# A change to a kernel

A Trainium2 kernel in raw Bass. Each change is traced through the code before it is run; then its result is given, and at the end why.

## The inputs

From the reference program:

~~~python
kernel_name = 'mk_gnn_preln_d4_gnn_r32_d9e126'
~~~

The reference program's inputs, by name, type and shape:

~~~text
x: float32 [3125, 16]
src: int32 [100000]
dst: int32 [100000]
edge_attr_16: float32 [100000, 16]
edge_type_8: int32 [100000]
edge_weight: float32 [100000]
L0_gnn_edge_emb: float32 [8, 256]
L0_gnn_w_ih: float32 [48, 16]
L0_gnn_w_hh: float32 [48, 16]
L0_gnn_b_ih: float32 [48]
L0_gnn_b_hh: float32 [48]
L1_gnn_W_msg: float32 [16, 256]
L1_gnn_b_msg: float32 [256]
L1_gnn_W_attn: float32 [16, 256]
L1_gnn_b_attn: float32 [256]
L2_gnn_w0: float32 [16, 128]
L2_gnn_b0: float32 [128]
L2_gnn_w1: float32 [128, 128]
L2_gnn_b1: float32 [128]
L2_gnn_w2: float32 [128, 128]
L2_gnn_b2: float32 [128]
L2_gnn_w3: float32 [128, 16]
L2_gnn_b3: float32 [16]
L3_gnn_W1: float32 [64, 32]
L3_gnn_b1: float32 [64]
L3_gnn_W2: float32 [16, 64]
L3_gnn_b2: float32 [16]
~~~

## The kernel

This version passes the check below. Parts that the changes do not touch are left out, as marked.

~~~python
from contextlib import ExitStack
import concourse.bass as bass
from concourse import mybir
ALU = mybir.AluOpType
ACT = mybir.ActivationFunctionType
AX = mybir.AxisListType
F32 = mybir.dt.float32
I32 = mybir.dt.int32
BF16 = mybir.dt.bfloat16
FP16 = mybir.dt.float16
P = 128
N, E, D = 3125, 100000, 16
NB = -(-N // P)
NP = NB * P
TAIL = N - (NB - 1) * P
EP, EC = P, 784
MAIN, REST = E // P, E % P
NX = NB + 1
NS = 8
SC = EC // NS
TB = 8
NT = -(-2 * ((E + NB * (2 * P - 1)) // (2 * P)) // (2 * TB)) * 2 * TB
SLOTS = NT * P
IT = NT // (2 * TB)
ONE, FIELDS, REC = 16, 17, 24
WGT, SRC, TIX, LO, SRCC, KEY, LOE, NF = range(8)
K17 = D + 1
COUNTED = "the tables are counted on chip from node indices and cut to the last block"
CENTRE = N // 2
FAR = -3.0e38
PARTS = [(0, 0), (1, 0), (2, 0), (0, 1), (1, 1), (0, 2)]
KP = len(PARTS) * K17
BT = 8
NT2 = -(-(E // P + NB * NB) // (2 * BT)) * 2 * BT
SLOTS2 = NT2 * P
WIDTH_SLOTS = 32
GROUPS = -(-NB // 4)
# ... lines 38 to 43 stand in the diff
    def sb(name, shape, dt=F32):
        return ctx.enter_context(nc.sbuf_tensor(f"{stage}_{name}", shape, dt))
    def ps(name, shape, dt=F32):
        return ctx.enter_context(nc.psum_tensor(f"{stage}_{name}", shape, dt))
    def sem(name):
        made = nc.alloc_semaphore(f"{stage}_{name}")
        ctx.callback(PAST.append, made)
        return made
    return sb, ps, sem
PAST = []
def renew_semaphores(nc):
    nc.clear_and_free_semaphores(list(PAST))
    PAST.clear()
    with nc.Block():
        pass
def record_keys(nc, a, m):
    with ExitStack() as ctx:
        sb, ps, sem = makers(nc, ctx, "rec")
        dst_i, src_i, typ_i, tmp_i = (sb(n, [EP, EC], I32) for n in ("dst_i", "src_i", "typ_i", "tmp_i"))
        tmp2_i = sb("tmp2_i", [EP, EC], I32)
        wgt = sb("wgt", [EP, EC])
        feat = sb("feat", [EP, EC * D // 4])
        rows = sb("rows", [SC, 2, 8, EP])
        turned = ps("turned", [SC, 2, 4, P])
        idx_in, feat_in, feat_free = sem("idx_in"), sem("feat_in"), sem("feat_free")
        keys, mid, rec = sem("keys"), sem("mid"), sem("rec")
        turned_s, rows_s, rows_out, consts = sem("turned_s"), sem("rows_s"), sem("rows_out"), sem("consts")
        hole = sb("hole", [P, 32 * REC])
        hole2 = sb("hole2", [P, 64, 2])
        holes_s, hole_s = sem("holes_s"), sem("hole_s")
        edges = m.edges[:, :].rearrange("p (c k) -> p c k", k=REC)
        feats = a["edge_attr_16"][0:MAIN * P, :].rearrange("(p c) d -> p (c d)", p=P)
        filled, tail_in = sem("filled"), sem("tail_in")
        block = ctx.enter_context(nc.Block())
        @block.sync
        def _(sp):
            for k, (to, name) in enumerate(((dst_i, "dst"), (src_i, "src"), (typ_i, "edge_type_8"), (wgt, "edge_weight"))):
                sp.dma_start(to[:, 0:MAIN], a[name][0:MAIN * P].rearrange("(p c) -> p c", p=P)).then_inc(idx_in, 16)
                sp.wait_ge(filled, k + 1)
                sp.dma_start(to[0:REST, MAIN:MAIN + 1], a[name][MAIN * P:E, None]).then_inc(idx_in, 16)
            q = EC * D // 4
            for c in range(4):
                if c:
                    sp.wait_ge(feat_free, c)
                n = min(q, MAIN * D - c * q)
                sp.dma_start(feat[:, 0:n], feats[:, c * q:c * q + n]).then_inc(feat_in, 16)
            sp.dma_start(feat[0:REST, n:n + D], a["edge_attr_16"][MAIN * P:E, :]).then_inc(tail_in, 16)
            sp.wait_ge(rows_s, 4)
            for k, dram in ((0, m.key_rows), (1, m.hi_rows)):
                sp.dma_start(dram.rearrange("(g t) p -> t g p", g=8), rows[:, k, :, :]).then_inc(rows_out, 16)
            sp.wait_ge(hole_s, 6)
            whole = m.slots.rearrange("(p c n) k -> p c (n k)", p=P, n=32)
            sp.dma_start(whole, hole[:, None, :].to_broadcast([P, NT // 32, 32 * REC])).then_inc(holes_s, 16)
            sp.dma_start(m.slots2[0:SLOTS2, :].rearrange("(p c n) k -> p c (n k)", p=P, n=64),
                         hole2[:, :, :].rearrange("p n k -> p (n k)")[:, None, :].to_broadcast([P, NT2 // 64, 128])).then_inc(holes_s, 16)
            sp.wait_ge(rows_out, 32)
            sp.wait_ge(holes_s, 32)
        @block.gpsimd
        def _(pool):
            pool.iota(m.iota_row[:, :], pattern=[[1, P]], base=0, channel_multiplier=0,
                      allow_small_or_imprecise_dtypes=True).then_inc(consts, 1)
            pool.iota(m.iota_col[:, :], pattern=[[0, 1]], base=0, channel_multiplier=1,
                      allow_small_or_imprecise_dtypes=True).then_inc(consts, 1)
            pool.iota(m.iota_tiles[:, :], pattern=[[1, NT]], base=0, channel_multiplier=0,
                      allow_small_or_imprecise_dtypes=True).then_inc(consts, 1)
            pool.memset(m.zero_row[:, :], 0.0).then_inc(consts, 1)
        @block.vector
        def _(dve):
            for to, value in ((dst_i, NB * P), (src_i, 0), (typ_i, 0), (wgt, 0.0)):
                nc.vector.memset(to[:, MAIN:EC], value).then_inc(filled, 1)
            dve.wait_ge(consts, 3)
            nc.vector.tensor_scalar(m.ident[:, :], m.iota_row[:, :], m.iota_col[:, 0:1], None, ALU.is_equal).then_inc(keys, 1)
            nc.vector.tensor_scalar(m.below[:, :], m.iota_row[:, :], m.iota_col[:, 0:1], None, ALU.is_lt).then_inc(keys, 1)
            nc.vector.tensor_scalar(m.above[:, :], m.iota_row[:, :], m.iota_col[:, 0:1], None, ALU.is_gt).then_inc(keys, 1)
            hv = hole[:, :].rearrange("p (n k) -> p n k", k=REC)
            nc.vector.memset(hole[:, :], 0.0).then_inc(hole_s, 1)
            dve.wait_ge(hole_s, 1)
            nc.vector.memset(hv[:, :, FIELDS + LO], -1.0).then_inc(hole_s, 1)
            nc.vector.memset(hv[:, :, FIELDS + KEY], -1.0).then_inc(hole_s, 1)
            nc.vector.memset(hv[:, :, FIELDS + SRCC], -3.0 * CENTRE).then_inc(hole_s, 1)
# ... lines 124 to 177 left out
def histogram(nc, m):
    with ExitStack() as ctx:
# ... lines 180 to 186 left out
        past, blk_f = sb("past", [NB, NT]), sb("blk_f", [1, NT])
# ... lines 188 to 190 left out
        block = ctx.enter_context(nc.Block())
# ... lines 192 to 195 left out
        def _(dve):
# ... lines 197 to 229 left out
            h = NT // 2
# ... lines 231 to 237 left out
        def _(pe):
# ... lines 239 to 255 left out
            h = NT // 2
# ... lines 257 to 259 left out
def rank_and_scatter(nc, m):
    with ExitStack() as ctx:
# ... lines 262 to 281 left out
        block = ctx.enter_context(nc.Block())
# ... lines 283 to 290 left out
        def _(dve):
# ... lines 292 to 301 left out
            def place(i, h):
# ... lines 303 to 322 left out
                nc.vector.scalar_tensor_tensor(row_i[:, h], pos[:, 2, :], float(NT), pos[:, 1, :], ALU.mult,
# ... lines 324 to 383 left out
def weights(nc, a, m):
    with ExitStack() as ctx:
# ... lines 386 to 389 left out
        block = ctx.enter_context(nc.Block())
# ... lines 391 to 452 left out
def bucket_table(nc, m):
    with ExitStack() as ctx:
# ... lines 455 to 461 left out
        block = ctx.enter_context(nc.Block())
# ... lines 463 to 510 left out
def adjacency(nc, m):
    total = NT2 // BT
    with ExitStack() as ctx:
# ... lines 514 to 525 left out
        block = ctx.enter_context(nc.Block())
# ... lines 527 to 614 left out
def normalise(nc, m, stage):
    with ExitStack() as ctx:
# ... lines 617 to 619 left out
        block = ctx.enter_context(nc.Block())
# ... lines 621 to 643 left out
def type_table(nc, m):
    with ExitStack() as ctx:
# ... lines 646 to 648 left out
        block = ctx.enter_context(nc.Block())
# ... lines 650 to 662 left out
    with ExitStack() as ctx:
# ... lines 664 to 666 left out
        block = ctx.enter_context(nc.Block())
# ... lines 668 to 696 left out
def middle(nc, m):
    part, groups, DEEP = NT // 8, NT // TB, 24
    turns, wide = NT // 32, 32 * NB
    with ExitStack() as ctx:
        sb, ps, sem = makers(nc, ctx, "mid")
        idx, ring = sb("idx", [P, NT], I32), sb("ring", [P, DEEP, TB, 2 * D])
# ... lines 703 to 706 left out
        src_i, hi_i, lo_i = (sb(n, [P, NT], I32) for n in ("src_i", "hi_i", "lo_i"))
        real, hi, hot, lo = sb("real", [P, NT]), sb("hi", [P, NT]), sb("hot", [P, NT, NB], BF16), sb("lo", [P, NT], BF16)
# ... lines 709 to 713 left out
        trash = sb("trash", [P, NT])
        pos = real
        rec2, row2, edge = sb("rec2", [P, NT, 2]), sb("row2", [P, NT], I32), sb("edge", [1, 2])
# ... lines 717 to 733 left out
        with ExitStack() as phase:
            seg_sb, _, _ = makers(nc, phase, "mids")
            rows, lows = seg_sb("rows", [part, 8, P]), seg_sb("lows", [part, 8, P], FP16)
            around = seg_sb("around", [P, 3, NT])
            ends_t, start, end = rows, around[:, 0, :], around[:, 2, :]
        block = ctx.enter_context(nc.Block())
# ... lines 740 to 747 left out
        def _(sp):
# ... lines 749 to 780 left out
            sp.dma_start(m.rec2_dram, rec2[:, :, :]).then_inc(kept, 16)
# ... lines 782 to 785 left out
        def _(pool):
            pool.iota(trash[:, :], pattern=[[1, NT]], base=SLOTS2, channel_multiplier=NT,
# ... lines 788 to 820 left out
        def _(dve):
# ... lines 822 to 847 left out
            for k in range(2):
                t = slice(k * NT // 2, (k + 1) * NT // 2)
                nc.vector.tensor_tensor(hot[:, t, :], hi[:, t][:, :, None].to_broadcast([P, NT // 2, NB]),
                                        m.iota_row[:, None, 1:NB + 1].to_broadcast([P, NT // 2, NB]),
                                        ALU.is_equal).then_inc(hot_all, 1)
            ends = rec2[:, :, :].bitcast(BF16)
            nc.vector.tensor_copy(ends[:, :, 0], lo_i[:, :]).then_inc(rec_s, 1)
            nc.vector.tensor_copy(ends[:, :, 1], low).then_inc(rec_s, 1)
            nc.vector.tensor_copy(rec2[:, :, 1], slot[:, :, WGT]).then_inc(rec_s, 1)
# ... lines 857 to 1003 left out
def gru(nc, m):
    with ExitStack() as ctx:
# ... lines 1006 to 1009 left out
        block = ctx.enter_context(nc.Block())
# ... lines 1011 to 1021 left out
    with ExitStack() as ctx:
# ... lines 1023 to 1027 left out
        block = ctx.enter_context(nc.Block())
# ... lines 1029 to 1071 left out
HT = NT // HB
# ... lines 1073 to 1117 left out
def attention_rows(nc, m):
    with ExitStack() as ctx:
# ... lines 1120 to 1123 left out
        block = ctx.enter_context(nc.Block())
# ... lines 1125 to 1141 left out
def segment_max(nc, m):
    with ExitStack() as ctx:
        sb, ps, sem = makers(nc, ctx, "mx")
        idx, ring = sb("idx", [P, NT], I32), sb("ring", [P, AHEAD, HB, W40])
# ... lines 1146 to 1155 left out
        block = ctx.enter_context(nc.Block())
# ... lines 1157 to 1237 left out
                pe.wait_ge(loaded[h], (q + 1) * 32)
                wait(pe, run_s, n)
                for c in range(2):
                    last = nc.tensor.matmul(net[:, c, :], m.w6[:, 256 + c * P:256 + (c + 1) * P], feat[:, h, :], start=True, stop=True)
                last.then_inc(net_s, 1)
            def turn(r):
                n, h = r.n, r.mod(2)
                if inside(n + 1):
                    sources(r.plus(1))
                    logits(r.plus(1))
                pe.wait_ge(run_s, n + 1)
                for k in range(2):
                    wait(pe, run_e_s, 2 * n + k - 1)
                    for j in range(2):
                        for c in range(2):
                            last = nc.tensor.transpose(back[k][:, j, c * P:(c + 1) * P],
                                                       run[:, h, c, (2 * k + j) * P:(2 * k + j + 1) * P], m.ident[:, :])
                    last.then_inc(back_s, 1)
                pe.wait_ge(hot_s, n + 1)
                wait(pe, kept, 2 * n)
                for k in range(2):
                    pe.wait_ge(run_e_s, 2 * n + k + 1)
                    for j in range(2):
                        last = nc.tensor.matmul(best[:, k, :], hot[:, h, 2 * k + j, :], run_e[:, h, 2 * k + j, :], start=j == 0,
                                                stop=j == 1, skip_group_check=True)
                last.then_inc(best_s, 1)
            start = Turn(0, 0, AHEAD)
            sources(start)
            logits(start)
            rounds(pe, HT, AHEAD, AHEAD, turn)
def split_top(nc, m):
    with ExitStack() as ctx:
        sb, ps, sem = makers(nc, ctx, "spt")
        step = sem("step")
        block = ctx.enter_context(nc.Block())
        @block.vector
        def _(dve):
            nc.vector.tensor_copy(m.top3[:, :, 0, :], m.top[:, :, :]).then_inc(step, 1)
            dve.wait_ge(step, 1)
            nc.vector.tensor_tensor(m.top[:, :, :], m.top[:, :, :], m.top3[:, :, 0, :], ALU.subtract).then_inc(step, 1)
            dve.wait_ge(step, 2)
            nc.vector.tensor_copy(m.top3[:, :, 1, :], m.top[:, :, :]).then_inc(step, 1)
            dve.wait_ge(step, 3)
            nc.vector.tensor_tensor(m.top3[:, :, 2, :], m.top[:, :, :], m.top3[:, :, 1, :], ALU.subtract).then_inc(step, 1)
def soft_sums(nc, m):
    turns, sets = NT // 2, 3
    period, last_ones = 12, (NT // 2) % 12
    with ExitStack() as ctx:
        sb, ps, sem = makers(nc, ctx, "sm")
        feat, low = sb("feat", [KP, 2, 512], BF16), sb("low", [P, 2, 512], FP16)
        hot_t, hot = sb("hot_t", [P, 2, 512], BF16), sb("hot", [P, 2, HB, P])
        both = sb("both", [P, 2, 2, 2, 256])
        rec2, row2 = m.rec2, m.row2
        nets = [ps(f"nets{k}", [P, 2, 2, 256]) for k in range(sets)]
        net_a, net_m = [n[:, 0] for n in nets], [n[:, 1] for n in nets]
        sums = [ps(f"sums{k}", [P, 512]) for k in range(2)]
        loaded = [sem("loaded0"), sem("loaded1")]
        names = ("hot_t_s", "hot_s", "net_s", "mult_s", "tops_s", "exp_s", "both_s", "sums_s", "kept", "cleared",
                 "order_in")
        (hot_t_s, hot_s, net_s, mult_s, tops_s, exp_s, both_s, sums_s, kept, cleared,
         order_in) = map(sem, names)
        block = ctx.enter_context(nc.Block())
        @block.sync
        def _(sp):
            low_rows = m.low_row.rearrange("(c n) -> c n", n=512)
            feats = m.feat_t.rearrange("k (c n) -> k c n", n=512)
            def load(q, h):
                n = 2 * q + h
                wait(sp, hot_t_s, n - 1)
                sp.dma_start(low[:, h], low_rows[bass.ds(n, 1)].to_broadcast([P, 512])).then_inc(loaded[h], 16)
                wait(sp, net_s, 2 * n - 2)
                sp.dma_start(feat[:, h], feats[:, bass.ds(n, 1), :].rearrange("k o n -> k (o n)")).then_inc(loaded[h], 16)
            load(0, 0)
            load(0, 1)
            sp.dma_start(rec2[:, :, :], m.rec2_dram).then_inc(order_in, 16)
            sp.dma_start(row2[:, :], m.row2_dram).then_inc(order_in, 16)
            with sp.Fori(0, HT // 2 - 1) as i:
                load(i + 1, 0)
                load(i + 1, 1)
        @block.gpsimd
# ... lines 1318 to 1323 stand in the diff
        def _(dve):
            def far_hot(r):
                h = r.mod(4) // 2
                dve.wait_ge(loaded[h], (r.div(4) + 1) * 32)
                wait(dve, tops_s, r.n - 2)
                nc.vector.tensor_scalar(hot_t[:, h], low[:, h], m.iota_col[:, 0:1], None, ALU.is_equal).then_inc(hot_t_s, 1)
            def spread_hot(r):
                wait(dve, sums_s, r.n - 2)
                one_hot(nc, m, LO, r.div(2), hot[:, r.mod(4) // 2]).then_inc(hot_s, 1)
            def enter(r):
                k = r.mod(sets)
                wide = [P, 2, 2 * D, D]
                src = m.held[:, bass.ds(r.n * 2, 2), :].rearrange("q t d -> q (t d)")[:, None, :, None].to_broadcast(wide)
                both_nets = nets[k][:, :, :, :].rearrange("q x t (i o) -> q x (t i) o", o=D)
                dve.wait_ge(net_s, r.n + 1)
                nc.vector.tensor_tensor(both_nets, both_nets, src, ALU.mult).then_inc(mult_s, 1)
            def weigh(r):
                dve.wait_ge(exp_s, r.n + 1)
                dve.wait_ge(mult_s, r.n + 1)
                h = r.mod(2)
                nc.vector.tensor_tensor(both[:, h, :, 1, :], net_m[r.mod(sets)][:, :, :], both[:, h, :, 0, :], ALU.mult).then_inc(both_s, 1)
            values = []
            def add(r):
                if r.p == 0:
                    values[:] = blocks_of(nc, m, mybir.EngineType.DVE, r.n, period if inside(r.n, turns - last_ones) else last_ones)
                row = m.acc[:, bass.ds(values[r.p], 1), :].rearrange("q o c -> q (o c)")
                dve.wait_ge(sums_s, r.n + 1)
                wait(dve, kept, r.n)
                nc.vector.tensor_tensor(row, row, sums[r.mod(2)][:, :], ALU.add).then_inc(kept, 1)
            def turn(r):
                more = inside(r.n + 2, turns)
                if r.mod(2) == 0 and more:
                    far_hot(r.plus(2))
                if more:
                    enter(r.plus(2))
                if inside(r.n + 1, turns):
                    weigh(r.plus(1))
                add(r)
                if r.mod(2) == 0 and more:
                    spread_hot(r.plus(2))
            nc.vector.memset(m.acc[:, :, :], 0.0).then_inc(cleared, 1)
            dve.wait_ge(cleared, 1)
            start = Turn(0, 0, period)
            far_hot(start)
            spread_hot(start)
            enter(start)
            enter(start.plus(1))
            weigh(start)
            rounds(dve, turns, period, last_ones, turn)
        @block.scalar
        def _(act):
            def turn(r):
                act.wait_ge(tops_s, r.n + 1)
                wait(act, sums_s, r.n - 1)
                nc.scalar.activation(both[:, r.mod(2), :, 0, :], net_a[r.mod(sets)][:, :, :], ACT.Exp).then_inc(exp_s, 1)
            rounds(act, turns, period, last_ones, turn)
        @block.tensor
        def _(pe):
            values = []
            def network(r):
                k, h = r.mod(sets), r.mod(4) // 2
                if r.mod(2) == 0:
                    pe.wait_ge(loaded[h], (r.div(4) + 1) * 32)
                wait(pe, both_s, r.n - sets + 1)
                for j in range(2):
                    c = (2 * r.mod(2) + j) * P
                    f = feat[:, h, c:c + P]
                    nc.tensor.matmul(net_a[k][:, j, :], f, m.w6[:, 256:512], start=j == 0, stop=False, skip_group_check=True)
                    last = nc.tensor.matmul(net_m[k][:, j, :], f, m.w6[:, 0:256], start=True, stop=True, skip_group_check=True)
                last.then_inc(net_s, 1)
            def top(r, b):
                k, h = r.mod(sets), r.mod(4) // 2
                if r.mod(2) == 0:
                    pe.wait_ge(hot_t_s, r.div(2) + 1)
                pe.wait_ge(mult_s, r.n + 1)
                for j in range(2):
                    c = (2 * r.mod(2) + j) * P
                    for part in range(3):
                        last = nc.tensor.matmul(net_a[k][:, j, :], hot_t[:, h, c:c + P],
                                                m.top3[:, bass.ds(b, 1), part, :].rearrange("q o c -> q (o c)"),
                                                start=False, stop=part == 2, skip_group_check=True)
                last.then_inc(tops_s, 1)
            def spread(r):
                h = r.mod(4) // 2
                if r.mod(2) == 0:
                    pe.wait_ge(hot_s, r.div(2) + 1)
                pe.wait_ge(both_s, r.n + 1)
                wait(pe, kept, r.n - 1)
                for j in range(2):
                    last = nc.tensor.matmul(sums[r.mod(2)][:, :], hot[:, h, 2 * r.mod(2) + j, :],
                                            both[:, r.mod(2), j].rearrange("q a c -> q (a c)"), start=j == 0, stop=j == 1)
                last.then_inc(sums_s, 1)
            def turn(r):
                if r.p == 0:
                    values[:] = blocks_of(nc, m, mybir.EngineType.PE, r.n + 2, period if inside(r.n, turns - last_ones) else last_ones - 2)
                if inside(r.n + 3, turns):
                    network(r.plus(3))
                if inside(r.n + 2, turns):
                    top(r.plus(2), values[r.p])
                if inside(r.n + 1, turns):
                    spread(r.plus(1))
            start = Turn(0, 0, period)
            first = blocks_of(nc, m, mybir.EngineType.PE, 0, 2)
            network(start)
            network(start.plus(1))
            network(start.plus(2))
            top(start, first[0])
            top(start.plus(1), first[1])
            spread(start)
            rounds(pe, turns, period, last_ones, turn)
def attend(nc, m):
    with ExitStack() as ctx:
        sb, ps, sem = makers(nc, ctx, "att")
        half = NB // 2 + 1
        none, total = sb("none", [P, half, 256]), sb("total", [P, NB, D])
        step = sem("step")
        block = ctx.enter_context(nc.Block())
        @block.gpsimd
        def _(pool):
            pool.wait_ge(m.ordered, 16 * NT)
        @block.vector
        def _(dve):
            c = [0]
            def link(ins):
                c[0] = c[0] + 1
                ins.then_inc(step, 1)
                dve.wait_ge(step, c[0])
            for b in (slice(0, half), slice(half, NB)):
                den, num = m.acc[:, b, 0:256], m.acc[:, b, 256:512]
                now = none[:, 0:b.stop - b.start, :]
                link(nc.vector.tensor_scalar(now, den, 0.0, None, ALU.is_equal))
                link(nc.vector.tensor_tensor(now, now, den, ALU.add))
                link(nc.vector.reciprocal(now, now))
                link(nc.vector.tensor_tensor(now, now, num, ALU.mult))
                link(nc.vector.tensor_reduce(total[:, b, :], now.rearrange("q b (i o) -> q b o i", i=D), AX.X, ALU.add))
            nc.vector.tensor_tensor(m.x[:, :, :], m.x[:, :, :], total[:, :, :], ALU.add).then_inc(step, 1)
def convolve(nc, m, stage, layer, width):
    with ExitStack() as ctx:
        sb, ps, sem = makers(nc, ctx, stage)
        sums = ps("sums", [width, NP])
        made, done = sem("made"), sem("done")
        block = ctx.enter_context(nc.Block())
        @block.sync
        def _(sp):
            for s in range(RING, NB):
                load_strip(nc, m, sp, NB * layer + s)
        @block.vector
        def _(dve):
            dve.wait_ge(made, 1)
            nc.vector.tensor_tensor(m.agg[0:width, :], sums[:, :], m.dinv_row[0:width, :], ALU.mult).then_inc(done, 1)
        @block.tensor
        def _(pe):
            for b in range(NB):
                nc.tensor.matmul(sums[:, b * P:(b + 1) * P], m.g[:, b, 0:width], m.twice[:, :], start=b % 4 == 0, stop=False,
                                 skip_group_check=True)
            for s in range(NB):
                k = NB * layer + s
                pe.wait_ge(m.strip_in[k % RING], 16 * (k // RING + 1))
                for c in range(0, N, 512):
                    w = min(512, N - c)
                    last = nc.tensor.matmul(sums[:, c:c + w], m.g[:, s, 0:width], m.strips[:, k % RING, c:c + w], start=False,
                                            stop=s == NB - 1, skip_group_check=True)
                last.then_inc(m.strip_used, 1)
            pe.wait_ge(m.strip_used, NB * (layer + 1))
            pe.sem_inc(made, 1)
def dense(nc, m, stage, k):
    with ExitStack() as ctx:
        sb, ps, sem = makers(nc, ctx, stage)
        out = ps("out", [P, NP])
        made, done = sem("made"), sem("done")
        block = ctx.enter_context(nc.Block())
        @block.tensor
        def _(pe):
            for c in range(0, NP, 512):
                w = min(512, NP - c)
                last = nc.tensor.matmul(out[:, c:c + w], m.conv_w[k][:, :], m.agg[0:D, c:c + w], start=True, stop=True)
            last.then_inc(made, 1)
        @block.scalar
        def _(act):
            act.wait_ge(made, 1)
            nc.scalar.activation(m.hidden[:, :], out[:, :], ACT.Relu, bias=m.conv_b[k][:, 0:1]).then_inc(done, 1)
def project(nc, m, stage, k, width, activate):
    with ExitStack() as ctx:
        sb, ps, sem = makers(nc, ctx, stage)
        out = ps("out", [P, NB, width])
        made, scaled, ready = sem("made"), sem("scaled"), sem("ready")
        block = ctx.enter_context(nc.Block())
        @block.scalar
        def _(act):
            if activate:
                nc.scalar.activation(m.hidden[:, :], m.agg[:, :], ACT.Relu, bias=m.conv_b[k - 1][:, 0:1]).then_inc(ready, 1)
        @block.tensor
        def _(pe):
            if activate:
                pe.wait_ge(ready, 1)
            for b in range(NB):
                last = nc.tensor.matmul(out[:, b, :], m.hidden[:, b * P:(b + 1) * P], m.conv_w[k][:, :], start=True, stop=True,
                                        skip_group_check=True)
            last.then_inc(made, 1)
        @block.vector
        def _(dve):
            dve.wait_ge(made, 1)
            nc.vector.tensor_tensor(m.g[:, :, 0:width], out[:, :, :], m.dinv[:, :, None].to_broadcast([P, NB, width]),
# ... lines 1527 to 1531 left out
def close_convolutions(nc, m):
    with ExitStack() as ctx:
# ... lines 1534 to 1536 left out
        block = ctx.enter_context(nc.Block())
# ... lines 1538 to 1551 left out
def node_factors(nc, m):
    with ExitStack() as ctx:
        sb, ps, sem = makers(nc, ctx, "nf")
        saved, loaded, scaled = sem("saved"), sem("loaded"), sem("scaled")
        block = ctx.enter_context(nc.Block())
# ... lines 1557 to 1571 left out
def sheaf_rows(nc, m):
    with ExitStack() as ctx:
# ... lines 1574 to 1576 left out
        block = ctx.enter_context(nc.Block())
# ... lines 1578 to 1590 left out
def sheaf_messages(nc, m):
    total = NT // TB
    with ExitStack() as ctx:
        sb, ps, sem = makers(nc, ctx, "sh")
        idx, ring, low = sb("idx", [P, NT], I32), sb("ring", [P, AHEAD, TB, HW]), sb("low", [P, 2, TB * P], FP16)
        hi_i, lo_i, hi, real = sb("hi_i", [P, NT], I32), sb("lo_i", [P, NT], I32), sb("hi", [P, NT]), sb("real", [P, NT])
# ... lines 1597 to 1612 left out
        block = ctx.enter_context(nc.Block())
# ... lines 1614 to 1813 left out
                                                stop=True, skip_group_check=True)
                last.then_inc(used, 1)
            def sources(r, first, end):
                n, h, slot = r.n, r.mod(2), r.mod(AHEAD)
                pe.wait_ge(outer_s, n + 1)
                for j in range(first, end):
                    last = nc.tensor.matmul(far_sums[:, 0:NB * D], hot[:, slot, TB + j, :], outer[:, h, j, :], start=False,
                                            stop=True, skip_group_check=True)
                if end == TB:
                    last.then_inc(far_used, 1)
            def turn(r):
                n = r.n
                if inside(n + 2, total):
                    far_ends(n + 2)
                if inside(n + 1, total):
                    turned_ends(r.plus(1))
                if inside(n - 2, total):
                    sources(r.plus(-2), 0, 2)
                if inside(n - 1, total):
                    spread(r.plus(-1))
                if inside(n - 2, total):
                    sources(r.plus(-2), 2, 4)
                if inside(n + 1, total):
                    network(n + 1)
                if inside(n - 2, total):
                    sources(r.plus(-2), 4, 6)
                if inside(n + 1, total):
                    vectors(n + 1, 0)
                if inside(n - 2, total):
                    sources(r.plus(-2), 6, TB)
                if inside(n + 1, total):
                    vectors(n + 1, 1)
            far_ends(0)
            turned_ends(Turn(0, 0, AHEAD))
            network(0)
            far_ends(1)
            for half in range(2):
                vectors(0, half)
            rounds(pe, total, AHEAD, AHEAD, turn)
            before, last = (Turn(total // AHEAD - 1, AHEAD - k, AHEAD) for k in (2, 1))
            sources(before, 0, TB)
            spread(last)
            sources(last, 0, TB)
def finish(nc, m, out):
    with ExitStack() as ctx:
        sb, ps, sem = makers(nc, ctx, "fin")
        done, saved = sem("done"), sem("saved")
        block = ctx.enter_context(nc.Block())
        @block.vector
        def _(dve):
            nc.vector.scalar_tensor_tensor(m.x[:, :, :].rearrange("q b d -> q (b d)"), m.h[:, :, :].rearrange("q b d -> q (b d)"), 0.0,
                                           m.x[:, :, :].rearrange("q b d -> q (b d)"), ALU.max, ALU.add).then_inc(done, 1)
        @block.sync
        def _(sp):
            sp.wait_ge(done, 1)
            sp.dma_start(out[0:(NB - 1) * P, :].rearrange("(b q) d -> q b d", q=P), m.x[:, 0:NB - 1, :]).then_inc(saved, 16)
            sp.dma_start(out[(NB - 1) * P:N, :], m.x[0:TAIL, NB - 1, :]).then_inc(saved, 16)
            sp.wait_ge(saved, 32)
_INS = ['x', 'src', 'dst', 'edge_attr_16', 'edge_type_8', 'edge_weight', 'L0_gnn_edge_emb', 'L0_gnn_w_ih', 'L0_gnn_w_hh',
        'L0_gnn_b_ih', 'L0_gnn_b_hh', 'L1_gnn_W_msg', 'L1_gnn_b_msg', 'L1_gnn_W_attn', 'L1_gnn_b_attn', 'L2_gnn_w0',
        'L2_gnn_b0', 'L2_gnn_w1', 'L2_gnn_b1', 'L2_gnn_w2', 'L2_gnn_b2', 'L2_gnn_w3', 'L2_gnn_b3', 'L3_gnn_W1',
        'L3_gnn_b1', 'L3_gnn_W2', 'L3_gnn_b2']
def build(nc, a, out):
    PAST.clear()
    m = Net()
    def dram(name, shape):
        return nc.dram_tensor(name, shape, F32).ap()
    m.key_rows, m.hi_rows = dram("key_rows", [EC, EP]), dram("hi_rows", [EC, EP])
    m.slots, m.spare = dram("slots", [SLOTS, REC]), dram("spare", [2, D])
    m.slot_keys, m.far_row, m.end_row = dram("slot_keys", [SLOTS + 2]), dram("far_row", [SLOTS]), dram("end_row", [SLOTS])
    m.feat_t = nc.dram_tensor("feat_t", [KP, SLOTS], BF16).ap()
    m.low_row = nc.dram_tensor("low_row", [SLOTS], FP16).ap()
    m.node40 = dram("node40", [NP, W40])
    m.typed, m.node20 = dram("typed", [NP * 8, D]), dram("node20", [NP, HW])
    m.slots2, m.base2, m.ends_dram = dram("slots2", [SLOTS2 + SLOTS, 2]), dram("base2", [NT * NB]), dram("ends_dram", [NB * NB])
    m.near, m.rec2_dram = dram("near", [NB, P, ROW]), dram("rec2_dram", [P, NT, 2])
    m.row2_dram = nc.dram_tensor("row2_dram", [P, NT], I32).ap()
    m.dinv_dram = dram("dinv_dram", [NP])
    with ExitStack() as ctx:
        def on(scope):
            return lambda name, shape, dt=F32: scope.enter_context(nc.sbuf_tensor(name, shape, dt))
        sb = on(ctx)
        m.pool_passed, m.pe_passed = ctx.enter_context(nc.semaphore("pool_passed")), ctx.enter_context(nc.semaphore("pe_passed"))
        m.ordered = ctx.enter_context(nc.semaphore("ordered"))
        m.fields = sb("fields", [P, NT, NF])
        m.ident_bf, m.widen, m.w6 = sb("ident_bf", [P, P], BF16), sb("widen", [3 * D, 256], BF16), sb("w6", [KP, 512], BF16)
        m.ident, m.below, m.above = (sb(n, [P, P]) for n in ("ident", "below", "above"))
        m.iota_row, m.iota_col = sb("iota_row", [P, P]), sb("iota_col", [P, 1])
        m.zero_row = sb("zero_row", [1, 512])
        m.pair = sb("pair", [1, NT // 2], I32)
        m.ends = sb("ends", [NB, NB])
        m.dis, m.dinv, m.indeg = sb("dis", [P, NB]), sb("dinv", [P, NB]), sb("indeg", [P, NB])
        m.x, m.h = sb("x", [P, NB, D]), sb("h", [P, NB, D])
        m.emb = sb("emb", [D, 8 * D])
        m.gru_i, m.gru_h = sb("gru_i", [D + 1, 4 * D]), sb("gru_h", [D + 1, 4 * D])
        shapes = [(D, P), (P, P), (P, P), (P, D)]
        m.conv_w = [sb(f"conv_w{k}", list(s)) for k, s in enumerate(shapes)]
        m.conv_b = [sb(f"conv_b{k}", [s[1], 1]) for k, s in enumerate(shapes)]
        m.mlp1, m.mlp_b1, m.mlp2, m.mlp_b2 = sb("mlp1", [2 * D, P]), sb("mlp_b1", [P, 1]), sb("mlp2", [P, 2 * D]), sb("mlp_b2", [P, 2 * D])
        early = ExitStack()
        m.blk_hot = on(early)("blk_hot", [NB, NT])
        with ExitStack() as scope:
            rb = on(scope)
            m.iota_tiles, m.edges = rb("iota_tiles", [P, NT]), rb("edges", [EP, EC * REC])
            m.key_f, m.hi_f, m.lo_f = (rb(n, [EP, EC]) for n in ("key_f", "hi_f", "lo_f"))
            m.lo_16, m.hi_16 = rb("lo_16", [EP, SC, NS], BF16), rb("hi_16", [EP, SC, NS], BF16)
            m.iota_16 = rb("iota_16", [P, P, 2], BF16)
            m.first = rb("first", [NX, NS, P])
            record_keys(nc, a, m)
            histogram(nc, m)
            rank_and_scatter(nc, m)
        weights(nc, a, m)
        with ExitStack() as scope:
            rb = on(scope)
            m.ht, m.sums = rb("ht", [D + 1, NP]), rb("sums", [P, NB, 20])
            normalise(nc, m, "n0")
            type_table(nc, m)
            middle(nc, m)
            m.mt = rb("mt", [D + 1, NP])
            gru(nc, m)
        early.close()
        renew_semaphores(nc)
        with ExitStack() as scope:
            rb = on(scope)
            m.rec2, m.row2 = rb("rec2", [P, NT, 2]), rb("row2", [P, NT], I32)
            m.top3, m.held = rb("top3", [P, NB, 3, 256], BF16), rb("held", [P, NT, D])
            normalise(nc, m, "n1")
            attention_rows(nc, m)
            with ExitStack() as tops:
                m.top = on(tops)("top", [P, NB, 256])
                segment_max(nc, m)
                split_top(nc, m)
            m.acc = rb("acc", [P, NB, 512])
            soft_sums(nc, m)
            attend(nc, m)
        renew_semaphores(nc)
        with ExitStack() as scope:
            rb = on(scope)
            m.table, m.marks = rb("table", [1, NT2 // BT, BT + 1], I32), rb("marks", [1, NB, 8], I32)
            bucket_table(nc, m)
            adjacency(nc, m)
        with ExitStack() as scope:
            rb = on(scope)
            m.strips, m.twice = rb("strips", [P, RING, NP]), rb("twice", [P, P])
            m.strip_in = [scope.enter_context(nc.semaphore(f"strip_in{k}")) for k in range(RING)]
            m.strip_used = scope.enter_context(nc.semaphore("strip_used"))
            m.g, m.agg, m.hidden, m.dinv_row = rb("g", [P, NB, P]), rb("agg", [P, NP]), rb("hidden", [P, NP]), rb("dinv_row", [P, NP])
            normalise(nc, m, "n2")
            node_factors(nc, m)
            convolve(nc, m, "c0", 0, D)
            dense(nc, m, "d0", 0)
            project(nc, m, "p1", 1, P, False)
            convolve(nc, m, "c1", 1, P)
            project(nc, m, "p2", 2, P, True)
            convolve(nc, m, "c2", 2, P)
            project(nc, m, "p3", 3, D, True)
            convolve(nc, m, "c3", 3, D)
            close_convolutions(nc, m)
        with ExitStack() as scope:
            rb = on(scope)
            m.wide3 = rb("wide3", [P, NB, 3, HW], BF16)
            normalise(nc, m, "n3")
            sheaf_rows(nc, m)
            sheaf_messages(nc, m)
            finish(nc, m, out)
def kernel(**inputs):
    import numpy as _np
# ... lines 1981 to 1993 left out
~~~

## The check

Each version is built for the chip and then run in the instruction-level simulator with its race detector on. The run must end, and the outputs must be finite and agree with the reference within bounds. A version can fail by a data race, a semaphore race, a deadlock, NaN or inf, wrong values, a read of memory that it has not written, or a refusal by the build. The simulator fills memory that was never written with NaN and refuses most reads of bytes that still belong to an earlier tile. The race detector takes semaphore waits and drains, with what follows from them, as order. Queue order serves between TensorE's matmuls and transposes, except in the row-tile case below; on another engine it does not order a compute instruction's write after an earlier compute instruction's read, whatever the distance. It also counts as data races, when nothing orders them, two engines on one PSUM bank and 32-partition quadrant, reads included; two matmuls from different row tiles of one tiling mode into one bank and quadrant; and two Pool instructions in which different Q7 cores both read or both write the same 16 partitions, the cores being counted from each operand's start partition. A wait on an engine's compute instruction covers its earlier compute instructions. Most reads of SBUF or PSUM bytes last written under another tensor's name are refused, padding included.

## Change 1, to the kernel above

~~~diff
--- before.py
+++ after.py
@@ -38,6 +38,7 @@
 ROW = GROUPS * 512
 RING = 8
 AHEAD = 4
+FLYING = 4
 class Net:
     pass
 def makers(nc, ctx, stage):
@@ -1318,6 +1319,8 @@
         def _(pool):
             pool.wait_ge(order_in, 32)
             for t in range(NT):
+                if t >= FLYING:
+                    pool.wait_ge(m.ordered, 16 * (t - FLYING + 1))
                 pool.indirect_dma_start(m.slots2, bass.IndirectOffsetOnAxis(ap=row2[:, t:t + 1], axis=0),
                                         rec2[:, t, :], None).then_inc(m.ordered, 16)
         @block.vector
~~~

### Trace

1. The diff, in order.
   - Hunk 1 adds the module constant `FLYING = 4`. It touches no buffer.
   - Hunk 2, in the GpSimd body of `soft_sums`, adds for `t >= 4` the line `pool.wait_ge(m.ordered, 16 * (t - FLYING + 1))` ahead of each indirect scatter. It touches only the semaphore `m.ordered`. No tensor, shape, PSUM bank or operand changes.

2. Sizes. E = 100000 and NB = 25, so NB * 255 = 6375 and 106375 // 256 = 415. Doubled that is 830, rounded up to a multiple of 16: NT = 832. The scatter loop has 832 trips, each adding 16, so the final count is 13312. That is the value `attend` awaits with `pool.wait_ge(m.ordered, 16 * NT)`.

3. Can the new wait block for ever?
   - t = 0..3: no wait, four scatters issued, increments worth 64 to come.
   - t = 4: the wait is for 16, with 64 on the way.
   - t = 5: the wait is for 32, with 80 on the way.
   - t = 400: the wait is for 16 * 397 = 6352, with 6400 issued.
   - t = 831: the wait is for 16 * 828 = 13248, with 13296 issued.
   
   Every threshold lies 48 below what has already been issued on the same queue. The scatters need only `row2` and `rec2`, already awaited by `pool.wait_ge(order_in, 32)`, where two loads add 16 each. No cycle forms.

4. Does `m.ordered` start at zero and stay uncleared? It is made in `build` with `nc.semaphore("ordered")`, outside `makers`, so it never enters `PAST` and `renew_semaphores` does not touch it. The printed code increments it only in this loop. The start value agrees with the total in step 2.

5. Could the added waits disturb data? The scatter reads `row2[:, t:t + 1]` and `rec2[:, t, :]`, loaded under those same tensors earlier in this block, and writes `m.slots2` in DRAM. None of these accesses moves. The GpSimd body issues nothing else in this block, so delaying it holds back no other engine's work inside the loop. The Block ends later; `attend` still awaits all 832. No new data race or stale read comes from this side.

6. Is each threshold met by one definite set of increments? At t = 4, scatters 0, 1, 2 and 3 are all issued, with no wait between them, and all add to the same `m.ordered`. The wait asks for 16. The intended meaning is that scatter 0 has landed. Scatter 1 finishing first also supplies 16, and so does a mixture of partial increments from several scatters.
   
   The Trainium skill's page on DMA says a DMA's 16 counts come from engines that finish independently. It also says that two DMAs in flight on one semaphore can let a wait for the earlier one pass before that one has fully landed, hence one semaphore per in-flight slot. Nothing there orders the counts of these scatters along the GpSimd queue across the engines.

7. Does the pattern repair itself later? At t = 5 the issued scatters are 0..4 and the wait is for 32; any two scatters' worth of counts serves. At t = 400 there are 6400 counts issued and 6352 wanted, so any shortfall of 48 may be spread over scatters that are still open. Because the earlier wait did not pin down a particular scatter, even the set still open is not fixed. Every one of the 828 waits is ambiguous, the first at t = 4.

8. Contrast inside the printed code. `loaded[h]` is split into two semaphores by parity. Within one `h` the consumer waits for `(q + 1) * 32`, the total of both loads, and the next load on that `h` follows consumption through `hot_t_s` and `net_s`. There the threshold equals everything issued. `strip_in` is likewise one semaphore per ring slot. The former use of `m.ordered` had a single wait at the full 13312, which only all increments together reach. The new partial waits lack that property.

9. Does it matter that no data depends on the partial wait? The values would come out the same, since the wait only throttles. But the check names a wait that different increments can meet as a failure in itself, whether or not data follows.

10. Weighing. Data, space, operands and liveness close in steps 2 to 5. What remains is the partial wait on a semaphore shared by four scatters in flight, present on every schedule from t = 4. The forecast is a semaphore race reported at that wait; the chance of passing rests on the detector treating scatters of one GpSimd queue as completing in order.

Verdict before the run: it fails with a semaphore race (chance of passing: 17 in 100).

### Result

The version failed with a semaphore race.

~~~text
SemaphoreRace: Pool (I-17380) waits for semaphore $102 ordered >= 16, which can be met by Pool (I-17368) (incremented it to 16) and also by Pool (I-17377) (incremented it to 64): on hardware the wait may pass after either.
~~~

## Trying a fix

Step 6 found it: $102 is `m.ordered`, Pool I-17380 waits for 16 at t = 4, I-17368 is scatter 0 (count 16) and I-17377 is scatter 3 (count 64). Each of the `FLYING` slots needs its own semaphore, which `attend` must await too.

~~~diff
--- before.py
+++ after.py
@@ -1321,7 +1321,7 @@
             for t in range(NT):
                 if t >= FLYING:
-                    pool.wait_ge(m.ordered, 16 * (t - FLYING + 1))
+                    pool.wait_ge(m.ordered[t % FLYING], 16 * (t // FLYING))
                 pool.indirect_dma_start(m.slots2, bass.IndirectOffsetOnAxis(ap=row2[:, t:t + 1], axis=0),
-                                        rec2[:, t, :], None).then_inc(m.ordered, 16)
+                                        rec2[:, t, :], None).then_inc(m.ordered[t % FLYING], 16)
         @block.vector
         def _(dve):
@@ -1444,5 +1444,6 @@
         @block.gpsimd
         def _(pool):
-            pool.wait_ge(m.ordered, 16 * NT)
+            for k in range(FLYING):
+                pool.wait_ge(m.ordered[k], 16 * (NT // FLYING))
         @block.vector
         def _(dve):
@@ -1898,5 +1899,5 @@
         sb = on(ctx)
         m.pool_passed, m.pe_passed = ctx.enter_context(nc.semaphore("pool_passed")), ctx.enter_context(nc.semaphore("pe_passed"))
-        m.ordered = ctx.enter_context(nc.semaphore("ordered"))
+        m.ordered = [ctx.enter_context(nc.semaphore(f"ordered{k}")) for k in range(FLYING)]
         m.fields = sb("fields", [P, NT, NF])
         m.ident_bf, m.widen, m.w6 = sb("ident_bf", [P, P], BF16), sb("widen", [3 * D, 256], BF16), sb("w6", [KP, 512], BF16)
~~~

Before scatter t, its slot has had t // 4 scatters, so the threshold is everything issued on that semaphore, and the next increment follows the wait. Each slot takes 832 / 4 = 208 scatters, hence 3328 in `attend`. Three more semaphores are held throughout, and a left-out use of `m.ordered` would break; both look unlikely. No data access moves. Chance of passing: 91 in 100.

The patched version passed the check.

The run confirms that one semaphore per in-flight slot removes the race; the patched version was not run on a chip. It is a cure: each throttle wait now stands for the scatter four trips back, and up to four scatters may still be in flight. It gives up three more semaphores and no part of the change. That the left-out lines bear the list was a guess, which the passing run bears out. No hunk was tested alone.

## Why change 1 failed

The message and the skill page on DMA give the rule: a partial wait on a semaphore shared by DMAs in flight does not show which has landed. Before the change, the only printed wait was for the full 13312.

On a chip the wait could truly pass early (not run), but in the printed lines it only throttles: `row2` and `rec2` are already loaded, and `attend` still awaited every scatter.

The trace in hindsight. Step 6 decided it, with step 3's count of what is issued at `t = 4`. The result settles step 10's doubt whether the detector treats scatters on one GpSimd queue as completing in order: it does not.

Step 8 is false in one place: "There the threshold equals everything issued." It holds for the wait in `far_hot`. By the wait in `network`, the next `low` load, 16 more, may already be issued, since it waits on `hot_t_s` alone. That is safe, because `far_hot` had already waited for the 32 that `network` counts, so the extra increment is ordered after them. The numbers 832, 13312, 828 and 48 recount correctly.

To carry over. When a wait is put on a semaphore that several DMAs share, such as a throttle in a loop, compare its threshold with everything already issued on that semaphore; if more may have been issued before the earlier DMAs are known to have landed, the wait does not identify which DMA has landed, even where no data depends on it.
